# A change to a kernel

A Trainium2 kernel in raw Bass. Each change is traced through the code before it is run; then its result is given, and at the end why.

## The inputs

The reference program's inputs, by name, type and shape:

~~~text
L0_attn_a_x: float32 [1, 1024, 512]
L0_attn_a_wq: float32 [512, 512]
L0_attn_a_wk: float32 [512, 512]
L0_attn_a_wv: float32 [512, 512]
L0_attn_a_wo: float32 [512, 512]
L0_attn_b_Wq: float32 [4096, 512]
L0_attn_b_Wk: float32 [1024, 512]
L0_attn_b_Wv: float32 [1024, 512]
L0_attn_b_Wo: float32 [512, 4096]
L0_attn_b_q_norm_w: float32 [128]
L0_attn_b_k_norm_w: float32 [128]
L0_ffn_W_base: float32 [512, 512]
L0_ffn_b_base: float32 [512]
L0_ffn_W_router: float32 [8, 512]
L0_ffn_lora_A: float32 [8, 16, 512]
L0_ffn_lora_B: float32 [8, 512, 16]
~~~

## The kernel

This version passes the check below. Parts that the changes do not touch are left out, as marked.

~~~python
from contextlib import ExitStack
import numpy as np
import concourse.bass as bass
from concourse import mybir
F32 = mybir.dt.float32
F32R = mybir.dt.float32r
BF16 = mybir.dt.bfloat16
# ... lines 8 to 13 stand in the diff
NT = T // P
KC = C // P
W = 512
LN_EPS = 1e-5
# ... lines 18 to 24 stand in the diff
NE, NR = 8, 16
ER = NE * NR
SCALING = 32.0 / 16.0
NEG = -1e30
SLIDE = T - P
def key_groups(i):
    return [(0, min(4, i + 1))] + ([(4, i - 3)] if i >= 4 else [])
def key_spans(i):
    w = P * (i + 1)
# ... lines 34 to 43 stand in the diff
    pe.matmul(out, lh, rl, start=False, stop=False)
    return pe.matmul(out, ll, rh, start=False, stop=stop)
def start_at_one(nc, semaphores):
    with nc.Block() as block:
        @block.sync
        def _(sp):
            for s in semaphores:
                sp.sem_inc(s, 1)
def layer_norm_block(nc, ctx, tag, x, xt_h, xt_l, weights, const, ps):
    def sem(name):
        return ctx.enter_context(nc.semaphore(f"{tag}_{name}"))
    with ExitStack() as own:
        def sb(name, shape, dt=F32):
            return own.enter_context(nc.sbuf_tensor(f"{tag}_{name}", shape, dt))
        stats = sb("stats", [P, NT, 6])
        mean_var = sb("mean_var", [P, NT, 2])
        var_eps = sb("var_eps", [P, NT])
# ... lines 61 to 67 stand in the diff
        var_ready = sem("var_ready")
        rstd_ready = sem("rstd_ready")
        xn_ready = sem("xn_ready")
        transposed = sem("transposed")
        high_done = sem("high_done")
        low_done = sem("low_done")
        block = own.enter_context(nc.Block())
# ... lines 75 to 81 stand in the diff
                dve.bn_stats(stats[:, i, :], x[:, i, :]).then_inc(stats_done, 1)
            for i in range(NT):
                dve.wait_ge(stats_done, i + 1)
                dve.bn_aggr(mean_var[:, i, :], stats[:, i, :]).then_inc(stats_done, 1)
            dve.wait_ge(stats_done, 2 * NT)
            dve.tensor_scalar(var_eps[:, :], mean_var[:, :, 1], LN_EPS, None, ALU.add).then_inc(var_ready, 1)
            dve.wait_ge(rstd_ready, 1)
            for i in range(NT + 1):
                if i < NT:
                    if i >= 2:
                        dve.wait_ge(transposed, i - 1)
                    dve.tensor_scalar(xn[:, i % 2, :], x[:, i, :], mean_var[:, i, 0:1], rstd[:, i:i + 1],
                                      ALU.subtract, ALU.mult).then_inc(xn_ready, 1)
                if i >= 1:
                    j = i - 1
                    dve.wait_ge(high_done, j + 1)
                    dve.tensor_tensor(xt_l[:, :, j * P:(j + 1) * P],
                                      ps[:, 4 + j % 2, :].rearrange("p (k t) -> p k t", k=KC),
                                      xt_h[:, :, j * P:(j + 1) * P].bitcast(F32), ALU.subtract).then_inc(low_done, 1)
        @block.gpsimd
        def _(pool):
            pool.wait_ge(var_ready, 1)
            pool.tensor_tensor(rstd[:, :], var_eps[:, :], const["neg_half"][:, 0:NT], ALU.pow).then_inc(rstd_ready, 1)
            for k, (_, high, low) in enumerate(weights):
                pool.wait_ge(w_high, k + 1)
                pool.tensor_tensor(low, raw[k][:, :], high.bitcast(F32), ALU.subtract).then_inc(w_low, 1)
        @block.tensor
        def _(pe):
            for i in range(NT):
                pe.wait_ge(xn_ready, i + 1)
                if i >= 2:
                    pe.wait_ge(low_done, i - 1)
                for k in range(KC):
                    last = pe.transpose(ps[:, 4 + i % 2, k * P:(k + 1) * P], xn[:, i % 2, k * P:(k + 1) * P],
                                        const["ident"][:, :])
# ... lines 117 to 124 stand in the diff
                act.copy(xt_h[:, :, i * P:(i + 1) * P],
                         ps[:, 4 + i % 2, :].rearrange("p (k t) -> p k t", k=KC)).then_inc(high_done, 1)
def rotary_projection_block(nc, ctx, xt_h, xt_l, w_h, w_l, v_all, const, ps, parts_dram):
    def sem(name):
        return ctx.enter_context(nc.semaphore(f"pa_{name}"))
    with ExitStack() as own:
        def sb(name, shape, dt=F32):
            return own.enter_context(nc.sbuf_tensor(f"pa_{name}", shape, dt))
        prod = sb("prod", [P, 2, 4, C // 2])
        rot = sb("rot", [P, 2, 2 * C])
        part = sb("part", [P, 2, 3, 2 * C], BF16)
        stage = sb("stage", [P, 2, 3, 2 * KC, 2 * P], BF16)
# ... lines 137 to 146 left out
        stored = [sem(f"stored{b}") for b in range(2)]
        block = own.enter_context(nc.Block())
        @block.sync
        def _(sp):
# ... lines 151 to 160 stand in the diff
                if i >= 2:
                    pe.wait_ge(rot_done, i - 1)
                    pe.wait_ge(v_done, i - 1)
                cols = slice(i * P, (i + 1) * P)
                for k in range(KC):
                    for n in range(3):
                        last = three_pass(pe, ps[:, 3 * (i % 2) + n, :], (xt_h[:, k, cols], xt_l[:, k, cols]),
                                          (w_h[:, k, n * C:(n + 1) * C], w_l[:, k, n * C:(n + 1) * C]),
                                          k == 0, k == KC - 1)
                last.then_inc(projected, 1)
            def turn(i):
                pe.wait_ge(low_done, i + 1)
                for a in range(3):
                    n = 3 * i + a
                    if n >= 2:
                        pe.wait_ge(staged, n - 1)
                    for m in range(2 * KC):
                        last = pe.transpose(ps[:, 6 + n % 2, m * 64:(m + 1) * 64].bitcast(BF16),
                                            part[:, i % 2, a, m * P:(m + 1) * P], const["ident_bf"][:, :])
                    last.then_inc(transposed, 1)
            for i in range(NT + 1):
                if i < NT:
                    project(i)
                if i >= 1:
                    turn(i - 1)
        @block.scalar
        def _(act):
            for i in range(NT):
# ... lines 189 to 191 left out
                for n in range(2):
                    odd = ps[:, 3 * (i % 2) + n, :].rearrange("p (m two) -> p m two", two=2)[:, :, 1]
                    for f in range(2):
                        last = act.activation(prod[:, i % 2, 2 * n + f, :], odd, ACT.Copy,
                                              scale=const["trig"][:, i, 2 * (1 - n) + 1 - f:2 * (1 - n) + 2 - f])
                last.then_inc(prod_done, 1)
                act.copy(v_all[:, i, :], ps[:, 3 * (i % 2) + 2, :]).then_inc(v_done, 1)
# ... lines 199 to 201 left out
                act.copy(part[:, i % 2, 0, :], rot[:, i % 2, :]).then_inc(high_done, 1)
                act.wait_ge(rest1_done, i + 1)
                act.copy(part[:, i % 2, 1, :], rot[:, i % 2, :]).then_inc(mid_done, 1)
        @block.vector
        def _(dve):
            def take(i):
                for a in range(3):
# ... lines 209 to 215 stand in the diff
            for i in range(NT):
                dve.wait_ge(prod_done, i + 1)
                if i >= 2:
                    dve.wait_ge(low_done, i - 1)
                for n in range(2):
                    even = ps[:, 3 * (i % 2) + n, :].rearrange("p (m two) -> p m two", two=2)[:, :, 0]
                    out = rot[:, i % 2, n * C:(n + 1) * C].rearrange("p (m two) -> p m two", two=2)
                    cos = const["trig"][:, i, 2 * (1 - n):2 * (1 - n) + 1]
                    sin = const["trig"][:, i, 2 * (1 - n) + 1:2 * (1 - n) + 2]
                    dve.scalar_tensor_tensor(out[:, :, 0], even, cos, prod[:, i % 2, 2 * n, :], ALU.mult, ALU.subtract)
                    last = dve.scalar_tensor_tensor(out[:, :, 1], even, sin, prod[:, i % 2, 2 * n + 1, :],
                                                    ALU.mult, ALU.add)
                last.then_inc(rot_done, 1)
# ... lines 229 to 231 left out
                dve.tensor_tensor(rot[:, i % 2, :], rot[:, i % 2, :], part[:, i % 2, 0, :],
                                  ALU.subtract).then_inc(rest1_done, 1)
                dve.wait_ge(mid_done, i + 1)
# ... lines 235 to 272 stand in the diff
        recip_done = sem("recip_done")
# ... lines 274 to 321 stand in the diff
        @block.gpsimd
        def _(pool):
# ... lines 324 to 336 stand in the diff
                pool.tensor_copy(wo_h[:, k, :], wo_raw[:, k % 2, :]).then_inc(wo_high, 1)
                pool.wait_ge(wo_high, k + 1)
                pool.tensor_tensor(wo_l[:, k, :], wo_raw[:, k % 2, :], wo_h[:, k, :].bitcast(F32),
# ... lines 340 to 445 stand in the diff
def rotary_output_block(nc, ctx, x, o_all, w_h, w_l, const, ps):
    def sem(name):
        return ctx.enter_context(nc.semaphore(f"ro_{name}"))
    with ExitStack() as own:
        def sb(name, shape, dt=F32):
            return own.enter_context(nc.sbuf_tensor(f"ro_{name}", shape, dt))
        ot_h = sb("ot_h", [P, KC, T], F32R)
        ot_l = sb("ot_l", [P, KC, T], F32R)
        turned = sem("turned")
# ... lines 455 to 460 left out
        def _(pe):
            for i in range(NT + 1):
                if i < NT:
                    if i >= 2:
                        pe.wait_ge(low_done, i - 1)
                    for k in range(KC):
                        last = pe.transpose(ps[:, 4 + i % 2, k * P:(k + 1) * P], o_all[:, i, k * P:(k + 1) * P],
                                            const["ident"][:, :])
                    last.then_inc(turned, 1)
                if i >= 1:
# ... lines 471 to 474 left out
                    for k in range(KC):
                        last = three_pass(pe, ps[:, j % 2, :], (ot_h[:, k, j * P:(j + 1) * P], ot_l[:, k, j * P:(j + 1) * P]),
                                          (w_h[:, k, :], w_l[:, k, :]), k == 0, k == KC - 1)
                    last.then_inc(projected, 1)
        @block.scalar
        def _(act):
            for i in range(NT):
                act.wait_ge(turned, i + 1)
                act.copy(ot_h[:, :, i * P:(i + 1) * P],
                         ps[:, 4 + i % 2, :].rearrange("p (k t) -> p k t", k=KC)).then_inc(high_done, 1)
        @block.vector
        def _(dve):
# ... lines 487 to 496 left out
def ffn_block(nc, ctx, tag, x, xt_h, xt_l, w_h, w_l, wb_h, wb_l, const, ps, bias_dram, out_dram=None):
    def sem(name):
        return ctx.enter_context(nc.semaphore(f"{tag}_{name}"))
    N = C + ER + NE
    NA = ER + NE
    with ExitStack() as own:
        def sb(name, shape, dt=F32):
            return own.enter_context(nc.sbuf_tensor(f"{tag}_{name}", shape, dt))
        bias = sb("bias", [P, C])
# ... lines 506 to 524 left out
        turned = sem("turned")
# ... lines 526 to 530 left out
        stored = sem("stored")
        block = own.enter_context(nc.Block())
        @block.sync
        def _(sp):
# ... lines 535 to 541 left out
        def _(pe):
            def cols(i):
                return slice(i * P, (i + 1) * P)
            for i in range(NT):
                if i >= 2:
                    pe.wait_ge(hid_out, i - 1)
                for k in range(KC):
                    last = three_pass(pe, ps[:, 4 + i % 2, 0:NA], (xt_h[:, k, cols(i)], xt_l[:, k, cols(i)]),
# ... lines 550 to 619 left out
def alibi_attention_block(nc, ctx, x, xt_h, xt_l, w_h, w_l, const, ps, wqkv_dram, wo_dram):
    def sem(name):
        return ctx.enter_context(nc.semaphore(f"ab_{name}"))
    U = GB * NT
    NG = groups_before_b(U)
# ... lines 625 to 629 left out
    with ExitStack() as own:
        def sb(name, shape, dt=F32):
            return own.enter_context(nc.sbuf_tensor(f"ab_{name}", shape, dt))
        raw = sb("raw", [P, 2, NW])
# ... lines 634 to 646 left out
        prob = sb("prob", [P, 3, T])
        pt_h = sb("pt_h", [P, 2, NT, PAIR], F32R)
        pt_l = sb("pt_l", [P, 2, NT, PAIR], F32R)
        bias = sb("bias", [P, T])
        neg_max = sb("neg_max", [P, U])
        sums = sb("sums", [P, U])
        recip = sb("recip", [P, U])
        gate = sb("gate", [P, U])
        gate_pool = sb("gate_pool", [P, GB + KC])
        raw_in = [sem(f"raw_in{b}") for b in range(2)]
# ... lines 657 to 669 left out
        scored = sem("scored")
        shifted = sem("shifted")
        exped = sem("exped")
        recip_done = sem("recip_done")
        normed_act = sem("normed_act")
        normed_dve = sem("normed_dve")
        turned = sem("turned")
# ... lines 677 to 679 left out
        mixed = sem("mixed")
# ... lines 681 to 684 left out
        credited = [split, split_high, split_o, projected, squared, ms_ready, rms_ready, v_high, scaled,
                    qk_turned, qk_high, qk_low, bias_ready, scored, shifted, exped, recip_done, normed_act, normed_dve,
                    turned, pt_high, pt_low, mixed, o_high, o_low, out_done, added]
# ... lines 688 to 723 left out
                pool.tensor_tensor(gate_pool[:, n:n + 1], const["neg_half"][:, 0:1], const["neg_half"][:, 0:1], ALU.add)
# ... lines 725 to 727 left out
                    pool.tensor_tensor(rms[:, i, :], ms_eps[:, i, :], const["neg_half"][:, 0:GB + 1], ALU.pow).then_inc(rms_ready, 1)
# ... lines 729 to 773 left out
                def score(v):
                    hh, i = v // NT, v % NT
                    if v == 0:
                        pe.wait_ge(qk_low, 1 + NT * g + NT)
                    if v >= 2:
                        pe.wait_ge(shifted, 1 + U * g + v - 1)
                    for c, (k0, k1) in enumerate(key_spans(i)):
                        k1 = max(k1, k0 + PAIR)
                        last = three_pass(pe, ps[:, 2 * (v % 2) + c, 0:k1 - k0],
                                          (qt_h[:, hh, i * P:(i + 1) * P], qt_l[:, hh, i * P:(i + 1) * P]),
                                          (kt_h[:, k0:k1], kt_l[:, k0:k1]), True, True)
                    last.then_inc(scored, 1)
                def turn(v):
                    if by_act(v):
                        pe.wait_ge(normed_act, 1 + NA * g + normed_by_act(v + 1))
                    else:
                        pe.wait_ge(normed_dve, 1 + ND * g + normed_by_dve(v + 1))
                    for k, (j0, nb) in enumerate(key_groups(v % NT)):
                        n = groups_before_b(v) + k
                        if n >= 3:
                            pe.wait_ge(pt_low, 1 + NG * g + n - 2)
                        for j in range(nb):
                            last = pe.transpose(ps[:, 4 + n % 3, j * P:(j + 1) * P],
                                                prob[:, v % 3, (j0 + j) * P:(j0 + j + 1) * P], const["ident"][:, :])
                        last.then_inc(turned, 1)
                def mix(job, part):
                    pair = job % 4
                    if part == 0:
                        pe.wait_ge(pt_low, 1 + NG * g + groups_before_b(2 * job + 2))
                        if job >= 1:
                            pe.wait_ge(o_low, 1 + JOBS * g + job)
                    for j in range(part * (pair + 1), (part + 1) * (pair + 1)):
                        at = place(pair, j)
                        last = three_pass(pe, ps[:, 7, 0:PAIR], (v_h[:, j, :], v_l[:, j, :]),
                                          (pt_h[:, job % 2, at, :], pt_l[:, job % 2, at, :]),
                                          j == 0, j == 2 * pair + 1)
                    if part == 1:
                        last.then_inc(mixed, 1)
# ... lines 812 to 842 left out
        def _(act):
            with act.Fori(0, KVB) as g:
# ... lines 845 to 862 left out
                for s in range(U + 4):
                    if 0 <= s - 2 < U:
                        v = s - 2
                        job, col = v // 2, (v % 2) * P
                        for k, (j0, nb) in enumerate(key_groups(v % NT)):
# ... lines 868 to 870 left out
                            s0 = place(job % 4, j0)
# ... lines 872 to 878 left out
                    if s < U:
                        w = P * (s % NT + 1)
                        act.wait_ge(shifted, 1 + U * g + s + 1)
                        act.activation(prob[:, s % 3, 0:w], prob[:, s % 3, 0:w], ACT.Exp, bias=neg_max[:, s:s + 1],
                                       scale=-1.0, accum_out=sums[:, s:s + 1]).then_inc(exped, 1)
                    job = finished(s)
# ... lines 885 to 889 left out
        def _(dve):
            for part in (pt_h, pt_l):
                dve.tensor_scalar(part[:, :, NT - 1, 0:P], const["rel"][:, 0:2 * P].rearrange("p (b q) -> p b q", b=2),
                                  0.0, None, ALU.mult).then_inc(zeroed, 1)
            with dve.Fori(0, KVB) as g:
# ... lines 895 to 921 left out
                for s in range(U + 4):
# ... lines 923 to 925 left out
                    if s < U:
# ... lines 927 to 930 left out
                            dve.tensor_scalar(bias[:, :], const["rel"][:, :], const["slopes"][:, bass.ds(g * GB + s // NT, 1)],
                                              None, ALU.mult).then_inc(bias_ready, 1)
# ... lines 933 to 936 left out
                        dve.tensor_tensor_reduce(out=prob[:, s % 3, 0:w],
# ... lines 938 to 940 left out
                                                 accum_out=neg_max[:, s:s + 1]).then_inc(shifted, 1)
                    if 0 <= s - 1 < U:
                        v = s - 1
                        w = P * (v % NT + 1)
                        if not by_act(v):
                            dve.wait_ge(recip_done, 1 + U * g + v + 1)
                            dve.tensor_scalar(prob[:, v % 3, 0:w], prob[:, v % 3, 0:w], recip[:, v:v + 1], None,
                                              ALU.mult).then_inc(normed_dve, 1)
                    if 0 <= s - 2 < U:
                        v = s - 2
                        job, col = v // 2, (v % 2) * P
                        for k, (j0, nb) in enumerate(key_groups(v % NT)):
                            n = groups_before_b(v) + k
                            s0 = place(job % 4, j0)
                            dve.wait_ge(pt_high, 1 + NG * g + n + 1)
                            dve.tensor_tensor(pt_l[:, job % 2, s0:s0 + nb, col:col + P],
                                              ps[:, 4 + n % 3, 0:nb * P].rearrange("p (j q) -> p j q", q=P),
                                              pt_h[:, job % 2, s0:s0 + nb, col:col + P].bitcast(F32),
                                              ALU.subtract).then_inc(pt_low, 1)
                    job = finished(s)
                    if job is not None:
                        at = slice(job % 4 * PAIR, (job % 4 + 1) * PAIR)
                        dve.wait_ge(o_high, 1 + JOBS * g + job + 1)
                        dve.tensor_tensor(qt_l[:, job // 4, at], ps[:, 7, 0:PAIR],
                                          qt_h[:, job // 4, at].bitcast(F32),
                                          ALU.subtract).then_inc(o_low, 1)
                    if s > U:
                        add_out(s - U - 1)
                for i in range(3, NT):
                    add_out(i)
def hybrid_layer_kernel(nc, ins, out_dram):
    with ExitStack() as ctx:
        def sb(name, shape, dt=F32):
            return ctx.enter_context(nc.sbuf_tensor(name, shape, dt))
        x = sb("x", [P, NT, C])
        const = {
            "ident": sb("ident", [P, P]),
            "ident_bf": sb("ident_bf", [P, P], BF16),
            "rel": sb("rel", [P, T]),
            "trig": sb("trig", [P, NT, 4]),
            "slopes": sb("slopes", [P, HB]),
            "iota": sb("iota", [P, NE]),
            "neg_half": sb("neg_half", [P, NT]),
            "w_norm": sb("w_norm", [P, DB]),
# ... lines 985 to 991 stand in the diff
            @block.sync
            def _(sp):
                for i in range(NT):
                    sp.dma_start(x[:, i, :], ins["x"][i * P:(i + 1) * P, :]).then_inc(loaded, 16)
                for name in ("ident", "rel", "trig", "slopes", "iota"):
                    sp.dma_start(const[name][:], ins[name]).then_inc(loaded, 16)
                sp.dma_start(w_norm2[:, :, :], ins["w_norm"].partition_broadcast(P)).then_inc(loaded, 16)
                sp.wait_ge(loaded, 16 * (NT + 6))
            @block.vector
            def _(dve):
                dve.memset(const["neg_half"][:, :], -0.5)
                dve.wait_ge(loaded, 16 * (NT + 6))
                dve.tensor_copy(const["ident_bf"][:, :], const["ident"][:, :])
                dve.scalar_tensor_tensor(const["w_norm"][:, :], w_norm2[:, 0, :], DB ** -0.5, w_norm2[:, 1, :],
                                         ALU.mult, ALU.mult).then_inc(made, 1)
                dve.wait_ge(made, 1)
        def with_xt(tag, w_drams, use):
            with ExitStack() as own:
                xt_h = own.enter_context(nc.sbuf_tensor(f"{tag}_xt_h", [P, KC, T], F32R))
                xt_l = own.enter_context(nc.sbuf_tensor(f"{tag}_xt_l", [P, KC, T], F32R))
                parts, pieces = [], []
                for m, dram in enumerate(w_drams):
                    rows, n = dram.shape
                    high, low = (own.enter_context(nc.sbuf_tensor(f"{tag}_w{m}_{part}", [P, rows // P, n], F32R))
                                 for part in "hl")
                    parts += [high, low]
                    pieces += [(dram[k * P:(k + 1) * P, :], high[:, k, :], low[:, k, :]) for k in range(rows // P)]
                layer_norm_block(nc, ctx, f"{tag}n", x, xt_h, xt_l, pieces, const, ps)
                use(xt_h, xt_l, *parts)
# ... lines 1021 to 1023 left out
        with ExitStack() as rotary:
            v_all = rotary.enter_context(nc.sbuf_tensor("v_all", [P, NT, C], F32))
            with_xt("a", [ins["wa"]], lambda h, l, w_h, w_l: rotary_projection_block(
                nc, ctx, h, l, w_h, w_l, v_all, const, ps, parts_dram))
            o_all = rotary.enter_context(nc.sbuf_tensor("o_all", [P, NT, C], F32))
# ... lines 1029 to 1036 left out
def tables():
    p = np.arange(P, dtype=np.float32)[:, None]
    rel = np.arange(T, dtype=np.float32)[None, :] - np.float32(SLIDE) - p
    rel = np.where(rel > 0, np.float32(NEG), rel).astype(np.float32)
    theta = (np.arange(NT, dtype=np.float32)[None, :] * P + p)
    cos, sin = np.cos(theta), np.sin(theta)
    scale = np.float32(DA ** -0.5)
# ... lines 1044 to 1072 left out
def kernel(**inputs):
# ... lines 1074 to 1077 left out
    ins = {n: nc.dram_tensor(f"in_{n}", a.shape, mybir.dt.from_np(a.dtype), kind="ExternalInput").ap()
# ... lines 1079 to 1083 left out
~~~

## The check

Each version is built for the chip and then run in the instruction-level simulator with its race detector on. The run must end, and the outputs must be finite and agree with the reference within bounds. A version can fail by a data race, a semaphore race, a deadlock, NaN or inf, wrong values, a read of memory that it has not written, or a refusal by the build. The simulator fills memory that was never written with NaN and refuses most reads of bytes that still belong to an earlier tile.

## Change 1, to the kernel above

~~~diff
--- before.py
+++ after.py
@@ -8,6 +8,7 @@
 U32 = mybir.dt.uint32
 ALU = mybir.AluOpType
 ACT = mybir.ActivationFunctionType
+AX = mybir.AxisListType
 P = 128
 T = 1024
 C = 512
@@ -18,7 +19,6 @@
 HA, DA = 32, 16
 GA = 4
 NGA = HA // GA
-SLOTS = 8
 HB, KVB, DB = 32, 8, 128
 GB = HB // KVB
 RMS_EPS = 1e-6
@@ -34,10 +34,6 @@
     return [(0, min(w, W))] + ([(W, w)] if w > W else [])
 def groups_before_b(u):
     return sum(len(key_groups(v % NT)) for v in range(u))
-def unit_a(u):
-    return u // 16, u // 4 % 4, 4 * (u // 16) + u % 4
-def groups_before_a(u):
-    return sum(len(key_groups(unit_a(v)[2])) for v in range(u))
 def three_pass(pe, out, lhs, rhs, start, stop):
     (lh, ll), (rh, rl) = lhs, rhs
     pe.matmul(out, lh, rh, start=start, stop=False)
@@ -61,7 +57,7 @@
         rstd = sb("rstd", [P, NT])
         xn = sb("xn", [P, 2, C])
         raw = [sb(f"raw{k}", [P, src.shape[-1]]) for k, (src, _, _) in enumerate(weights)]
-        raw_in = [sem(f"raw_in{k}") for k in range(len(weights))]
+        raw_in = sem("raw_in")
         w_high = sem("w_high")
         w_low = sem("w_low")
         stats_done = sem("stats_done")
@@ -75,7 +71,7 @@
         @block.sync
         def _(sp):
             for k, (src, _, _) in enumerate(weights):
-                sp.dma_start(raw[k][:, :], src).then_inc(raw_in[k], 16)
+                sp.dma_start(raw[k][:, :], src).then_inc(raw_in, 16)
         @block.vector
         def _(dve):
             for i in range(NT):
@@ -117,8 +113,8 @@
                 last.then_inc(transposed, 1)
         @block.scalar
         def _(act):
+            act.wait_ge(raw_in, 16 * len(weights))
             for k, (_, high, _) in enumerate(weights):
-                act.wait_ge(raw_in[k], 16)
                 act.copy(high, raw[k][:, :]).then_inc(w_high, 1)
             for i in range(NT):
                 act.wait_ge(transposed, i + 1)
@@ -151,10 +147,12 @@
             for h in range(NT // 2):
                 sp.wait_ge(staged, 6 * (h + 1))
                 for a in range(3):
-                    sp.dma_start(parts_dram[a].rearrange("(m p) t -> p m t", p=P)[:, :, 2 * h * P:2 * (h + 1) * P],
-                                 stage[:, h % 2, a, :, :]).then_inc(stored[h % 2], 16)
+                    for n in range(2):
+                        rows = parts_dram[a].rearrange("(n m p) t -> n p m t", n=2, p=P)
+                        sp.dma_start(rows[n, :, 0:KC, 2 * h * P:2 * (h + 1) * P],
+                                     stage[:, h % 2, a, n * KC:(n + 1) * KC, :]).then_inc(stored[h % 2], 16)
             for b in range(2):
-                sp.wait_ge(stored[b], 16 * 3 * (NT // 4))
+                sp.wait_ge(stored[b], 16 * 6 * (NT // 4))
         @block.tensor
         def _(pe):
             def project(i):
@@ -209,7 +207,7 @@
                     n = 3 * i + a
                     dve.wait_ge(transposed, n + 1)
                     if i % 2 == 0 and i >= 4:
-                        dve.wait_ge(stored[i // 2 % 2], 16 * 3 * (i // 4))
+                        dve.wait_ge(stored[i // 2 % 2], 16 * 6 * (i // 4))
                     dve.tensor_copy(stage[:, i // 2 % 2, a, :, (i % 2) * P:(i % 2 + 1) * P],
                                     ps[:, 6 + n % 2, :].bitcast(BF16).rearrange("p (m t) -> p m t", t=P)
                                     ).then_inc(staged, 1)
@@ -235,38 +233,63 @@
                 dve.tensor_tensor(part[:, i % 2, 2, :], rot[:, i % 2, :], part[:, i % 2, 1, :],
                                   ALU.subtract).then_inc(low_done, 1)
             take(NT - 1)
+A_SETS = [("edge", 0, 0), ("rest", 0, 2), ("full", 1, 0), ("full", 1, 2), ("edge", 1, 4), ("rest", 1, 6)]
+A_STEPS = [(k, h) for k, (kind, _, _) in enumerate(A_SETS) for h in (range(0, GA, 2) if kind == "rest" else range(GA))]
+A_SET_END = [max(t for t, (k, _) in enumerate(A_STEPS) if k == n) for n in range(len(A_SETS))]
+A_BODY = 4
+A_PARTS = 3
+A_ROWS = 6 * DA
+def blocks_a(k):
+    kind, _, j = A_SETS[k]
+    return {"edge": [(j, 0, 0), (j + 1, P, W + P), (j + 3, 3 * P, W)],
+            "rest": [(j, 2 * P, 0)],
+            "full": [(j, 0, 0), (j + 1, 0, W)]}[kind]
 def rotary_attention_block(nc, ctx, v_all, o_all, wo_h, wo_l, const, ps, parts_dram, wo_dram):
     def sem(name):
         return ctx.enter_context(nc.semaphore(f"ra_{name}"))
-    U = GA * NT
-    NU = 2 * U
-    NG = groups_before_a(U)
-    HALF = U // 2
+    S = len(A_STEPS)
+    SETS = len(A_SETS)
+    UNITS = GA * NT
+    PIECES = [(hh, i, c, span) for hh in range(GA) for i in range(NT) for c, span in enumerate(key_spans(i))]
+    NP = len(PIECES)
+    LAST_PIECE = 15
+    SPLIT_AT, MAX_AT = 15, 16
+    ROWS = A_ROWS + A_PARTS
+    LINKS = 5
+    FIRST_BANKS = (0, 1, 2, 3, 4, 5)
+    PIECE_BANKS = (4, 5, 7)
+    SHIFT = 4
     with ExitStack() as own:
         def sb(name, shape, dt=F32):
             return own.enter_context(nc.sbuf_tensor(f"ra_{name}", shape, dt))
-        q_st = [sb(f"q_st{b}", [P, GA, T], BF16) for b in range(2)]
-        k_st = [sb(f"k_st{b}", [P, GA, T], BF16) for b in range(2)]
+        q_st = [sb(f"q_st{b}", [P, GA, T], BF16) for b in range(A_BODY)]
+        k_st = [sb(f"k_st{b}", [P, GA, T], BF16) for b in range(A_BODY)]
         v4 = [sb(f"v4{b}", [P, NT, GA, 32]) for b in range(2)]
-        prob = sb("prob", [P, 4, T])
-        pt = sb("pt", [P, GA, 8, W])
-        neg_max = sb("neg_max", [P, NU])
-        mask = sb("mask", [P, T])
+        pt = sb("pt", [P, 3, GA, 2 * W])
+        mask = sb("mask", [P, P], BF16)
+        part_max = sb("part_max", [P, 2, UNITS])
+        row_max = sb("row_max", [P, UNITS])
+        max_rest = sb("max_rest", [P, UNITS])
+        max_part = sb("max_part", [P, A_PARTS, UNITS], BF16)
+        max_rows = sb("max_rows", [P, P], BF16)
         o_rows = sb("o_rows", [P, 2, W])
         recip = sb("recip", [P, 4, GA])
-        gate = sb("gate", [P, NU])
         gate_pool = sb("gate_pool", [P, 2])
         wo_raw = sb("wo_raw", [P, 2, C])
         wo_in = [sem(f"wo_in{k}") for k in range(KC)]
         wo_high = sem("wo_high")
         wo_low = sem("wo_low")
-        loaded = [sem(f"loaded{b}") for b in range(2)]
+        copied = sem("copied")
+        loaded = [sem(f"loaded{b}") for b in range(A_BODY)]
+        max_in = [sem(f"max_in{b}") for b in range(A_BODY)]
+        made = sem("made")
+        piece_scored = sem("piece_scored")
+        piece_max = sem("piece_max")
+        link = sem("link")
+        max_turned = sem("max_turned")
+        max_out = sem("max_out")
         scored = sem("scored")
-        shifted = sem("shifted")
         exped = sem("exped")
-        turned = sem("turned")
-        taken_act = sem("taken_act")
-        taken_dve = sem("taken_dve")
         mixed = sem("mixed")
         rows_out = sem("rows_out")
         rows_turned = sem("rows_turned")
@@ -274,48 +297,56 @@
         heads_out = sem("heads_out")
         v4_zeroed = sem("v4_zeroed")
         v4_ready = sem("v4_ready")
-        mask_ready = sem("mask_ready")
-        credited = [scored, shifted, exped, turned, taken_act, taken_dve, mixed, rows_out, rows_turned,
-                    recip_done, heads_out, v4_ready]
+        credited = [piece_scored, piece_max, link, max_turned, max_out, scored, exped, mixed, rows_out,
+                    rows_turned, recip_done, heads_out, v4_ready]
         start_at_one(nc, credited)
         block = own.enter_context(nc.Block())
-        def unit(v):
-            return (v // U, *unit_a(v % U))
-        def before(v):
-            return NG * (v // U) + groups_before_a(v % U)
-        def of_act(n):
-            return (n + 1) // 2
-        def of_dve(n):
-            return n // 2
-        def slot(half, j):
-            return (j + 4 * half) % 8
-        def take_groups(eng, copy, done, it, v, parity):
-            b, half, hh, i = unit(v)
-            for k, (j0, nb) in enumerate(key_groups(i)):
-                n = before(v) + k
-                if n % 2 != parity:
-                    continue
-                eng.wait_ge(turned, 1 + 2 * NG * it + n + 1)
-                eng.wait_ge(mixed, 1 + 4 * it + 2 * b + (1 if half and j0 else 0))
-                s0 = slot(half, j0)
-                col = (i % 4) * P
-                copy(pt[:, hh, s0:s0 + nb, col:col + P],
-                     ps[:, 4 + n % 2, 0:nb * P].rearrange("p (j q) -> p j q", q=P)).then_inc(done, 1)
+        def count(each, it, g, n):
+            return 1 + A_BODY * each * it + each * g + n
+        def pieces_before(t):
+            total = sum(k1 - k0 + W // 4 for _, _, _, (k0, k1) in PIECES)
+            n, width = 0, 0
+            while n < NP and width * LAST_PIECE < t * total:
+                width += PIECES[n][3][1] - PIECES[n][3][0] + W // 4
+                n += 1
+            return n
+        def jobs_at(tau, lag):
+            return [(g, half) for g in range(A_BODY) for half in range(2)
+                    if S * g + A_SET_END[1 if half == 0 else SETS - 1] + 2 + lag == tau]
         @block.sync
         def _(sp):
+            def load(b, group):
+                rows = [parts_dram[a].rearrange("(n g h d) t -> n g d h t", n=2, g=NGA + 2, h=GA) for a in range(A_PARTS)]
+                for s, (qa, ka) in enumerate(((0, 0), (0, 1), (0, 2), (1, 0), (1, 1), (2, 0))):
+                    at = slice(s * DA, (s + 1) * DA)
+                    for dst, n, a in ((q_st[b], 0, qa), (k_st[b], 1, ka)):
+                        src = rows[a][n, group] if isinstance(group, int) else rows[a][n, bass.ds(group, 1)].squeeze(0)
+                        sp.dma_start(dst[at, :, :], src).then_inc(loaded[b], 16)
             def load_wo(k):
                 sp.dma_start(wo_raw[:, k % 2, :], wo_dram[k * P:(k + 1) * P, :]).then_inc(wo_in[k], 16)
+            def store_max(b):
+                for a in range(A_PARTS):
+                    sp.dma_start(q_st[b][A_ROWS + a:A_ROWS + a + 1, :, :],
+                                 max_rows[a * UNITS:(a + 1) * UNITS, :]).then_inc(max_in[b], 16)
+            load(0, 0)
+            load(1, 1)
             load_wo(0)
             load_wo(1)
-            with sp.Fori(0, NGA // 2) as it:
-                for b in range(2):
-                    sp.wait_ge(scored, 1 + NU * it)
-                    rows = [parts_dram[a].rearrange("(n g h d) t -> n g d h t", n=2, g=NGA, h=GA) for a in range(3)]
-                    for s in range(SLOTS):
-                        at = slice(s * DA, (s + 1) * DA)
-                        for dst, n, a in ((q_st[b], 0, s // 3), (k_st[b], 1, s % 3)):
-                            sp.dma_start(dst[at, :, :], rows[a][n, bass.ds(2 * it + b, 1), :, :, :].squeeze(0)
-                                         ).then_inc(loaded[b], 16)
+            for a in range(A_PARTS):
+                rows = parts_dram[a].rearrange("(n r) t -> n r t", n=2)
+                sp.dma_start(rows[:, C:C + 2 * GA * DA, :], rows[:, 0:2 * GA * DA, :]).then_inc(copied, 16)
+            sp.wait_ge(max_out, 1 + 1)
+            store_max(0)
+            sp.wait_ge(copied, 16 * A_PARTS)
+            with sp.Fori(0, NGA // A_BODY) as it:
+                for g in range(A_BODY):
+                    sp.wait_ge(scored, count(S, it, max(0, g - 1), 0))
+                    load((g + 2) % A_BODY, A_BODY * it + g + 2)
+                    sp.wait_ge(max_out, count(1, it, g + 1, 1))
+                    store_max((g + 1) % A_BODY)
+            for b in range(A_BODY):
+                sp.wait_ge(loaded[b], 16 * 12 * (3 if b < 2 else 2))
+            sp.wait_ge(max_in[0], 16 * A_PARTS * 3)
             for k in range(2, KC):
                 sp.wait_ge(wo_low, k - 1)
                 load_wo(k)
@@ -324,13 +355,13 @@
             for b in range(2):
                 pool.memset(v4[b][:, :, :, DA + 1:32], 0.0).then_inc(v4_zeroed, 1)
                 pool.memset(v4[b][:, :, :, DA:DA + 1], 1.0).then_inc(v4_zeroed, 1)
-            with pool.Fori(0, NGA // 2) as it:
-                for b in range(2):
-                    pool.wait_ge(mixed, 1 + 4 * it)
-                    pool.tensor_tensor(gate_pool[:, b:b + 1], const["neg_half"][:, 0:1], const["neg_half"][:, 0:1],
-                                       ALU.add)
-                    pool.tensor_copy(v4[b][:, :, :, 0:DA],
-                                     v_all[:, :, bass.ds((2 * it + b) * (GA * DA), GA * DA)]
+            with pool.Fori(0, NGA // A_BODY) as it:
+                for g in range(A_BODY):
+                    pool.wait_ge(mixed, count(SETS, it, max(0, g - 1), 0))
+                    pool.tensor_tensor(gate_pool[:, g % 2:g % 2 + 1], const["neg_half"][:, 0:1],
+                                       const["neg_half"][:, 0:1], ALU.add)
+                    pool.tensor_copy(v4[g % 2][:, :, :, 0:DA],
+                                     v_all[:, :, bass.ds((A_BODY * it + g) * (GA * DA), GA * DA)]
                                      .rearrange("p t (h d) -> p t h d", h=GA)).then_inc(v4_ready, 1)
             for k in range(KC):
                 pool.wait_ge(wo_in[k], 16)
@@ -340,106 +371,162 @@
                                    ALU.subtract).then_inc(wo_low, 1)
         @block.tensor
         def _(pe):
-            with pe.Fori(0, NGA // 2) as it:
-                def score(v):
-                    b, half, hh, i = unit(v)
-                    if v % U == 0:
-                        pe.wait_ge(loaded[b], 16 * 2 * SLOTS * (it + 1))
-                    if v == 0:
-                        pe.wait_ge(shifted, 1 + NU * it)
-                    elif v >= 2:
-                        pe.wait_ge(shifted, 1 + NU * it + v - 1)
-                    for c, (k0, k1) in enumerate(key_spans(i)):
-                        last = pe.matmul(ps[:, 2 * (v % 2) + c, 0:k1 - k0], q_st[b][:, hh, i * P:(i + 1) * P],
-                                         k_st[b][:, hh, k0:k1], start=True, stop=True)
-                    last.then_inc(scored, 1)
-                def turn(v):
-                    b, half, hh, i = unit(v)
-                    pe.wait_ge(exped, 1 + NU * it + v + 1)
-                    for k, (j0, nb) in enumerate(key_groups(i)):
-                        n = before(v) + k
-                        if n < 2:
-                            pe.wait_ge(taken_dve if n % 2 else taken_act, 1 + NG * it)
-                        else:
-                            pe.wait_ge(taken_dve if n % 2 else taken_act, 1 + NG * it + n // 2)
-                        for j in range(nb):
-                            last = pe.transpose(ps[:, 4 + n % 2, j * P:(j + 1) * P],
-                                                prob[:, v % 4, (j0 + j) * P:(j0 + j + 1) * P], const["ident"][:, :])
-                        last.then_inc(turned, 1)
-                def mix(job):
-                    b, half = job // 2, job % 2
-                    n = before(HALF * (job + 1))
-                    pe.wait_ge(taken_act, 1 + NG * it + of_act(n))
-                    pe.wait_ge(taken_dve, 1 + NG * it + of_dve(n))
-                    pe.wait_ge(rows_out, 1 + 4 * it + job)
-                    pe.wait_ge(v4_ready, 1 + 2 * it + b + 1)
-                    nj = 4 * half + 4
-                    for j in range(nj):
-                        off = max(0, (j - 4 * half) * P)
-                        for hh in range(GA):
-                            last = pe.matmul(ps[32 * hh:32 * hh + 32, 6, off:W], v4[b][:, j, hh, :],
-                                             pt[:, hh, slot(half, j), off:W], start=(j == 0), stop=(j == nj - 1))
+            def piece(it, g, n, banks=PIECE_BANKS):
+                hh, i, c, (k0, k1) = PIECES[n]
+                b = g % A_BODY
+                if n == 0:
+                    pe.wait_ge(loaded[b], 16 * 12 * (it + 1 + g // A_BODY))
+                pe.wait_ge(piece_max, count(NP, it, g, n + 1 - len(banks)) if n >= len(banks) or g else 1)
+                if n == 0:
+                    pe.wait_ge(max_out, count(1, it, g, 0))
+                out = ps[:, banks[n % len(banks)], 0:k1 - k0]
+                last_span = k1 == P * (i + 1)
+                last = pe.matmul(out, q_st[b][0:A_ROWS, hh, i * P:(i + 1) * P], k_st[b][0:A_ROWS, hh, k0:k1],
+                                 start=True, stop=not last_span)
+                if last_span:
+                    last = pe.matmul(out[:, k1 - k0 - P:k1 - k0], const["ident_bf"][:, :], mask[:, :],
+                                     start=False, stop=True)
+                last.then_inc(piece_scored, 1)
+            def turn_max(it, g):
+                pe.wait_ge(link, count(LINKS, it, g, LINKS))
+                pe.transpose(ps[0:A_PARTS * UNITS, 4, 0:P // 2].bitcast(BF16), max_part[:, :, :].rearrange("p a u -> p (a u)"),
+                             const["ident_bf"][:, :]).then_inc(max_turned, 1)
+            def score(it, tau):
+                g, t = tau // S, tau % S
+                k, h = A_STEPS[t]
+                kind, half, _ = A_SETS[k]
+                if t == 0:
+                    pe.wait_ge(max_in[g], 16 * A_PARTS * (it + 1))
+                pe.wait_ge(exped, 1 + A_BODY * S * it + max(0, tau - 1))
+                for m in range(2 if kind == "rest" else 1):
+                    for j, q0, col in blocks_a(k):
+                        n = W - q0
+                        own_keys = kind != "full"
+                        bank, col = 2 * (t % 2) + (m if kind == "rest" else col // W), col % W
+                        out = ps[:, bank, col:col + n]
+                        last = pe.matmul(out, k_st[g][0:ROWS, h + m, j * P:(j + 1) * P],
+                                         q_st[g][0:ROWS, h + m, half * W + q0:(half + 1) * W],
+                                         start=True, stop=not own_keys)
+                        if own_keys:
+                            last = pe.matmul(out[:, 0:P], mask[:, :], const["ident_bf"][:, :], start=False, stop=True)
+                last.then_inc(scored, 1)
+            def mix(it, g, k, n):
+                kind, half, _ = A_SETS[k]
+                j, q0, col = blocks_a(k)[n]
+                if n == 0:
+                    pe.wait_ge(exped, count(S, it, g, A_SET_END[k] + 1))
+                if j == 0:
+                    pe.wait_ge(heads_out, count(2, it, g, half))
+                if k == 0 and n == 0:
+                    pe.wait_ge(v4_ready, count(1, it, g, 1))
+                for hh in range(GA):
+                    last = pe.matmul(ps[32 * hh:32 * hh + 32, 6, q0:W], v4[g % 2][:, j, hh, :],
+                                     pt[:, k % 3, hh, col:col + W - q0], start=j == 0, stop=kind == "rest")
+                if n == len(blocks_a(k)) - 1:
                     last.then_inc(mixed, 1)
-                def turn_rows(job):
-                    pe.wait_ge(rows_out, 1 + 4 * it + job + 1)
-                    pe.wait_ge(heads_out, 1 + 4 * it + job)
-                    for t in range(4):
-                        last = pe.transpose(ps[:, 7, t * P:(t + 1) * P], o_rows[:, job % 2, t * P:(t + 1) * P],
-                                            const["ident"][:, :])
-                    last.then_inc(rows_turned, 1)
-                for s in range(NU + 4):
-                    if s < NU:
-                        score(s)
-                    if 0 <= s - 2 < NU:
-                        turn(s - 2)
-                    if s >= 18 and (s - 18) % HALF == 0:
-                        mix((s - 18) // HALF)
-                    if s >= 19 and (s - 19) % HALF == 0:
-                        turn_rows((s - 19) // HALF)
+            def turn_rows(it, g, half):
+                job = 2 * g + half
+                pe.wait_ge(rows_out, count(2, it, g, half + 1))
+                for t in range(4):
+                    last = pe.transpose(ps[:, 6, t * P:(t + 1) * P], o_rows[:, job % 2, t * P:(t + 1) * P],
+                                        const["ident"][:, :])
+                last.then_inc(rows_turned, 1)
+            pe.wait_ge(made, 2)
+            pe.wait_ge(v4_zeroed, 4)
+            for n in range(NP):
+                piece(0, 0, n, FIRST_BANKS)
+            turn_max(0, 0)
+            for n in range(pieces_before(SHIFT)):
+                piece(0, 1, n, PIECE_BANKS)
+            pe.wait_ge(made, A_BODY + 2)
+            with pe.Fori(0, NGA // A_BODY) as it:
+                for tau in range(A_BODY * S + 3):
+                    g, t = tau // S, tau % S
+                    if g < A_BODY:
+                        score(it, tau)
+                    for gg in range(A_BODY):
+                        for k in range(SETS):
+                            n = tau - (S * gg + A_SET_END[k] + 2)
+                            if 0 <= n < len(blocks_a(k)):
+                                mix(it, gg, k, n)
+                    if g < A_BODY:
+                        g, t = (tau + SHIFT) // S, (tau + SHIFT) % S
+                        for n in range(pieces_before(t), pieces_before(t + 1)):
+                            piece(it, g + 1, n)
+                        if t == MAX_AT:
+                            turn_max(it, g + 1)
+                    for gg, half in jobs_at(tau, 1):
+                        turn_rows(it, gg, half)
         @block.scalar
         def _(act):
-            with act.Fori(0, NGA // 2) as it:
-                for s in range(NU + 4):
-                    if s < NU:
-                        i = unit(s)[3]
-                        w = P * (i + 1)
-                        act.wait_ge(shifted, 1 + NU * it + s + 1)
-                        act.activation(prob[:, s % 4, 0:w], prob[:, s % 4, 0:w], ACT.Exp,
-                                       bias=neg_max[:, s:s + 1], scale=-1.0).then_inc(exped, 1)
-                    if 0 <= s - 2 < NU:
-                        take_groups(act, act.copy, taken_act, it, s - 2, 0)
-                    if s >= 18 and (s - 18) % HALF == 0:
-                        job = (s - 18) // HALF
-                        act.wait_ge(mixed, 1 + 4 * it + job + 1)
-                        act.copy(o_rows[:, job % 2, :], ps[:, 6, :]).then_inc(rows_out, 1)
+            with act.Fori(0, NGA // A_BODY) as it:
+                for tau in range(A_BODY * S + 3):
+                    g, t = tau // S, tau % S
+                    if g < A_BODY:
+                        k, h = A_STEPS[t]
+                        act.wait_ge(scored, count(S, it, g, t + 1))
+                        act.wait_ge(mixed, 1 + A_BODY * SETS * it + max(0, SETS * g + k - 2))
+                        pair = ps[:, 2 * (t % 2):2 * (t % 2) + 2, :]
+                        if A_SETS[k][0] == "rest":
+                            act.activation(pt[:, k % 3, h:h + 2, 0:W // 2], pair[:, :, 0:W // 2], ACT.Exp).then_inc(exped, 1)
+                        else:
+                            act.activation(pt[:, k % 3, h, :], pair.rearrange("p a b -> p (a b)"), ACT.Exp).then_inc(exped, 1)
+                    for gg, half in jobs_at(tau, 0):
+                        act.wait_ge(mixed, count(SETS, it, gg, 2 if half == 0 else SETS))
+                        act.copy(o_rows[:, half, :], ps[:, 6, :]).then_inc(rows_out, 1)
         @block.vector
         def _(dve):
-            dve.tensor_scalar(mask[:, :], const["rel"][:, :], 0.5 * NEG, NEG, ALU.is_le, ALU.mult).then_inc(mask_ready, 1)
-            dve.wait_ge(mask_ready, 1)
-            dve.wait_ge(v4_zeroed, 4)
-            with dve.Fori(0, NGA // 2) as it:
-                for s in range(NU + 4):
-                    if s < NU:
-                        i = unit(s)[3]
-                        w = P * (i + 1)
-                        dve.wait_ge(scored, 1 + NU * it + s + 1)
-                        dve.wait_ge(turned, 1 + 2 * NG * it + (before(s - 3) if s >= 4 else 0))
-                        dve.memset(gate[:, s:s + 1], 0.0)
-                        dve.tensor_tensor_reduce(out=prob[:, s % 4, 0:w],
-                                                 in0=ps[:, 2 * (s % 2):2 * (s % 2) + 2, :].rearrange("p a b -> p (a b)")[:, 0:w],
-                                                 in1=mask[:, SLIDE - i * P:T], scale=-1.0, scalar=3e38,
-                                                 op0=ALU.add, op1=ALU.min,
-                                                 accum_out=neg_max[:, s:s + 1]).then_inc(shifted, 1)
-                    if 0 <= s - 2 < NU:
-                        take_groups(dve, dve.tensor_copy, taken_dve, it, s - 2, 1)
-                    if s >= 19 and (s - 19) % HALF == 0:
-                        job = (s - 19) // HALF
-                        b, half = job // 2, job % 2
-                        dve.wait_ge(rows_turned, 1 + 4 * it + job + 1)
-                        tok = ps[:, 7, :].rearrange("p (t h d) -> p t h d", t=4, h=GA)
+            def max_of_piece(it, g, n, banks=PIECE_BANKS):
+                hh, i, c, (k0, k1) = PIECES[n]
+                u = hh * NT + i
+                dve.wait_ge(piece_scored, count(NP, it, g, n + 1))
+                dve.tensor_reduce(part_max[:, c, u:u + 1], ps[:, banks[n % len(banks)], 0:k1 - k0], AX.X, ALU.max).then_inc(piece_max, 1)
+            def split_max(it, g):
+                dve.wait_ge(piece_max, count(NP, it, g, NP))
+                dve.tensor_tensor(row_max[:, :], part_max[:, 0, :], part_max[:, 1, :], ALU.max).then_inc(link, 1)
+                dve.wait_ge(link, count(LINKS, it, g, 1))
+                dve.tensor_scalar(max_part[:, 0, :], row_max[:, :], -1.0, None, ALU.mult).then_inc(link, 1)
+                dve.wait_ge(link, count(LINKS, it, g, 2))
+                dve.scalar_tensor_tensor(max_rest[:, :], row_max[:, :], -1.0, max_part[:, 0, :],
+                                         ALU.mult, ALU.subtract).then_inc(link, 1)
+                dve.wait_ge(link, count(LINKS, it, g, 3))
+                dve.tensor_copy(max_part[:, 1, :], max_rest[:, :]).then_inc(link, 1)
+                dve.wait_ge(link, count(LINKS, it, g, 4))
+                dve.tensor_tensor(max_part[:, 2, :], max_rest[:, :], max_part[:, 1, :], ALU.subtract).then_inc(link, 1)
+            def take_max(it, g):
+                dve.wait_ge(max_turned, count(1, it, g, 1))
+                if g:
+                    dve.wait_ge(max_in[g - 1], 16 * A_PARTS * (it + 1))
+                dve.tensor_copy(max_rows[0:A_PARTS * UNITS, :], ps[0:A_PARTS * UNITS, 4, 0:P // 2].bitcast(BF16)
+                                ).then_inc(max_out, 1)
+            dve.memset(part_max[:, 1, :], -3e38).then_inc(made, 1)
+            dve.tensor_scalar(mask[:, :], const["rel"][:, SLIDE:SLIDE + P], 0.5 * NEG, NEG, ALU.is_le, ALU.mult).then_inc(made, 1)
+            dve.wait_ge(made, 2)
+            for n in range(NP):
+                max_of_piece(0, 0, n, FIRST_BANKS)
+            split_max(0, 0)
+            take_max(0, 0)
+            for n in range(pieces_before(SHIFT)):
+                max_of_piece(0, 1, n, PIECE_BANKS)
+            for b in range(A_BODY):
+                dve.memset(k_st[b][A_ROWS:ROWS, :, :], 1.0).then_inc(made, 1)
+            with dve.Fori(0, NGA // A_BODY) as it:
+                for tau in range(A_BODY * S + 3):
+                    g, t = tau // S, tau % S
+                    if g < A_BODY:
+                        g, t = (tau + SHIFT) // S, (tau + SHIFT) % S
+                        for n in range(pieces_before(t), pieces_before(t + 1)):
+                            max_of_piece(it, g + 1, n)
+                        if t == SPLIT_AT:
+                            split_max(it, g + 1)
+                        if t == MAX_AT:
+                            take_max(it, g + 1)
+                    for gg, half in jobs_at(tau, 1):
+                        dve.wait_ge(rows_turned, count(2, it, gg, half + 1))
+                        tok = ps[:, 6, :].rearrange("p (t h d) -> p t h d", t=4, h=GA)
                         dve.reciprocal(recip[:, :, :], tok[:, :, :, DA]).then_inc(recip_done, 1)
-                        dve.wait_ge(recip_done, 1 + 4 * it + job + 1)
-                        dst = o_all[:, 4 * half:4 * half + 4, bass.ds((2 * it + b) * (GA * DA), GA * DA)]
+                        dve.wait_ge(recip_done, count(2, it, gg, half + 1))
+                        dst = o_all[:, 4 * half:4 * half + 4, bass.ds((A_BODY * it + gg) * (GA * DA), GA * DA)]
                         dve.tensor_tensor(dst.rearrange("p t (h d) -> p t h d", h=GA), tok[:, :, :, 0:DA],
                                           recip[:, :, :].unsqueeze(3).to_broadcast([P, 4, GA, DA]),
                                           ALU.mult).then_inc(heads_out, 1)
@@ -985,7 +1072,7 @@
         }
         w_norm2 = sb("w_norm2", [P, 2, DB])
         ps = ctx.enter_context(nc.psum_tensor("ps", [P, 8, W], F32))
-        parts_dram = [nc.dram_tensor(f"parts{a}", [2 * C, T], BF16, kind="Internal").ap() for a in range(3)]
+        parts_dram = [nc.dram_tensor(f"parts{a}", [2 * (C + 2 * GA * DA), T], BF16, kind="Internal").ap() for a in range(3)]
         loaded = ctx.enter_context(nc.semaphore("const_loaded"))
         made = ctx.enter_context(nc.semaphore("const_made"))
         with nc.Block() as block:
~~~

### Trace

**Step 1, hunks in order.**
- `AX` added. `SLOTS`, `unit_a` and `groups_before_a` removed.
- Layer norm: the `raw_in` list becomes one semaphore, and the scalar engine waits once for the total.
- Projection: each store splits in two by `n`, with counts 3 to 6.
- Attention: new schedule tables, four `q_st`/`k_st` buffers, `pt` [P,3,4,1024], bf16 `mask`, max buffers, new semaphores.
- Sync: load, row copies, `store_max`. Pool: `v4` per group.
- Tensor: `piece`, `turn_max`, `score`, `mix`, `turn_rows`, on banks 0-7.
- Scalar: exp straight into `pt`, copies of bank 6. Vector: piece maxima, split, head division.
- `parts_dram` grows to 1280 rows.

**Step 2, layer norm.** Could a partial sum meet the wait? `act.wait_ge(raw_in, 16 * len(weights))` equals everything ever added, so it means all landed. Pool reads `raw[k]` after `w_high`, which follows that wait.

**Step 3, parts layout.** Rows are 2*(512+128)=1280. The store view `(n m p)` has m=5 and writes 0:4. The load view has g=10, 64 rows per group. Rows 512:640 are filled from 0:128, making groups 8 and 9 copies of 0 and 1. The last load is `A_BODY * it + g + 2` = 4+3+2 = 9, in range. `sp.wait_ge(copied, 48)` precedes the loop; the two earlier loads touch groups 0 and 1 only. Stage reuse: at i=4, `stored[0]`>=96 is six stores, all of h=0.

**Step 4, load buffers.** One load is 12 DMAs, 192. Does a load overwrite a buffer being scored? S=4+2+4+4+4+2=20.
- g=0 and 1 fill buffers 2 and 3 after `scored`>=1+80it: the prior trip is done.
- g=2 fills buffer 0 after 1+80it+20: group 0 is scored.
- g=3 fills buffer 1 after +40.

Piece waits: group 4 needs `loaded[0]`>=192*(it+2), met by the g=2 load. Group 5 is the same on buffer 1. The final waits are 3 and 2 loads; they match. No following load can help a wait pass early, since each next load waits on scores that come after the earlier pieces.

**Step 5, maxima prologue.** NP: each head has 4+8=12 spans, so 48. Pieces use six banks; n=6 waits `piece_max`>=2, so piece 0 was read. Group 1 piece 0 takes bank 4 and waits only for 47, while piece 46 of group 0 was also in bank 4. Is that a conflict? `turn_max(0, 0)` stands between; it waits `link`>=6, which follows all 48 maxima, and piece 0 also waits `max_out`>=2. Closed. Within the loop 48%3=0, so bank 4 last held piece 45, and 46 reads are waited for.

**Step 6, max chain.** `part_max[:, 1, :]` is set to -3e38, so the rows with i<4 are defined. Each op of `split_max` waits the previous `link`. `max_part` is overwritten only after `take_max`, which waited `max_turned`. `max_rows` is overwritten after `max_in[g-1]`>=48*(it+1): for g=1, it=1 that is 96, from the prologue and it=0 g=3. The transpose is 128x96 bf16 to 96x128, unit step, even count, the form in which the Trainium skill's PSUM page says each element lands at its own address. The values are -max in three bf16 parts.

`store_max` moves [32,128] into [1,4,1024]. Both hold 4096 elements, and u=hh*8+i gives the right order. Whether the builder insists on equal shapes is not shown; no printed line refuses it.

**Step 7, SP and max counts.** The SP wait is `count(1, it, g + 1, 1)`=1+4it+g+2. At it=0, g=0 it needs 3: the credit, group 0, group 1. At g=3, it=1 it needs 10: credit 1, prologue 1, eight takes. Met. `max_in[0]` ends at 144, as waited.

**Step 8, score.** Rows are 96+3=99. The `k_st` ones rows are written by vector memsets from partition 96; tensor waits `made`>=6, that is 2+4. `q_st` rows 96-98 wait on `max_in[g]`. Edge set: j covers bank 0 cols 0:512; j+1 covers bank 1 cols 128:512; j+3 covers bank 1 cols 0:128. The j+3 start clears bits of all bank 1, but the j+1 group has already received its mask, so nothing is lost. The mask matmul gives mask[q,key] transposed onto the diagonal. All 1024 columns that exp reads are written; for rest sets only 0:256 are written and read. Bank reuse: `exped`>=1+80it+tau-1 covers tau-2.

**Step 9, pt and mix.** Set ends are 3,5,9,13,17,19; mixes start at 5,7,11,15,19,21. At tau 7, set 0's third block precedes set 1. Set G writes slot G%3 after `mixed`>=1+G-2, so set G-3 is finished. Set 3 starts at tau 10 and needs the mix of tau 7: no cycle. Half 0 takes keys 0,1,3,2; half 1 takes 0-3,4,5,7,6. `start=j == 0` comes first each time with q0=0, so the bits are cleared over all four quadrants.

**Step 10, bank 6.** Mix, scalar copy, row transposes and vector reads share it. The copy waits `mixed`; the transposes wait `rows_out`; vector waits `rows_turned`; the next j=0 mix waits `heads_out`. Half 0: tau 7, copy, turn at 8, next mix at 11. Half 1 of group 3: copy at 81, turn at 82, inside range(83). `o_rows` reuse follows later mixes on the same tensor queue. `recip` is rewritten only after `rows_turned`, itself behind the previous `heads_out`.

**Step 11, v4.** Group g reuses g-2; at g=2 the wait is `mixed`>=1+24it+6. Tensor waits `v4_zeroed`>=4 for the ones and zeros, and `v4_ready` per group.

**Step 12, deadlock order.** `take_max` of group 1 falls at tau 12, the split at 11. PE's `turn_max` needs `link`; vector reaches the split after the heads of tau 8, which need only PE's tau 8. Piece shift: tau 76-79 run group 5 pieces 0 to `pieces_before(4)`, and the next trip starts from there with the same counts. Pieces end at t=14, before the split at 15.

**Step 13, space and names.** `q_st`/`k_st` add 32 KiB; `prob` and `pt` free 16 plus 16, `mask` nearly 4; no real growth. Removed names are not used in printed lines. `tensor_reduce(..., AX.X, ALU.max)` argument order is not shown elsewhere. Reading two PSUM banks in one instruction is allowed by the Trainium skill's advanced details page.

**Step 14, weighing.** No fault was found. The riskiest new access is group 1's first piece in bank 4 after six-bank pieces, closed by `pe.wait_ge(max_out, count(1, it, g, 0))`. Residual doubt lies in the `store_max` shapes and unseen builder rules. The forecast is a pass.

Verdict before the run: it passes the check (chance of passing: 85 in 100).

### Result

The version passed the check.

## Why change 1 passed

A near version failed with a data race:

~~~text
RaceCondition: Serialization hazard (Pool instruction with Q7 core 0 writing SBUF partitions 96-111 then Pool instruction with Q7 core 6 writing SBUF partitions 96-111): the earlier instruction is Pool instruction #14 and engine Pool is only synchronized with Pool instructions through #10 when the current instruction issues; two Q7 cores both reading, or both writing, the same 16 SBUF partitions at the same time can corrupt data and hang the Pool engine (seen on trn2 hardware). Make the Pool engine wait for the earlier instruction's completion before it issues the current one.
Earlier instruction:
[cut]
~~~

From that version to this one (the hunks that bear on the fault; 10 others are left out):

~~~diff
--- before.py
+++ after.py
@@ -351,6 +353,4 @@
         @block.gpsimd
         def _(pool):
-            for b in range(A_BODY):
-                pool.memset(k_st[b][A_ROWS:ROWS, :, :], 1.0).then_inc(v4_zeroed, 1)
             for b in range(2):
                 pool.memset(v4[b][:, :, :, DA + 1:32], 0.0).then_inc(v4_zeroed, 1)
@@ -411,30 +411,33 @@
                             last = pe.matmul(out[:, 0:P], mask[:, :], const["ident_bf"][:, :], start=False, stop=True)
                 last.then_inc(scored, 1)
-            def mix(it, g, k):
-                kind, half, j0 = A_SETS[k]
-                pe.wait_ge(exped, count(S, it, g, A_SET_END[k] + 1))
-                first = j0 == 0 and kind != "rest"
-                if first:
-                    pe.wait_ge(rows_out, count(2, it, g, half))
-                if k == 0:
+            def mix(it, g, k, n):
+                kind, half, _ = A_SETS[k]
+                j, q0, col = blocks_a(k)[n]
+                if n == 0:
+                    pe.wait_ge(exped, count(S, it, g, A_SET_END[k] + 1))
+                if j == 0:
+                    pe.wait_ge(heads_out, count(2, it, g, half))
+                if k == 0 and n == 0:
                     pe.wait_ge(v4_ready, count(1, it, g, 1))
-                for j, q0, col in blocks_a(k):
-                    for hh in range(GA):
-                        last = pe.matmul(ps[32 * hh:32 * hh + 32, 6, q0:W], v4[g % 2][:, j, hh, :],
-                                         pt[:, k % 3, hh, col:col + W - q0], start=first and j == 0, stop=kind == "rest")
-                last.then_inc(mixed, 1)
+                for hh in range(GA):
+                    last = pe.matmul(ps[32 * hh:32 * hh + 32, 6, q0:W], v4[g % 2][:, j, hh, :],
+                                     pt[:, k % 3, hh, col:col + W - q0], start=j == 0, stop=kind == "rest")
+                if n == len(blocks_a(k)) - 1:
+                    last.then_inc(mixed, 1)
             def turn_rows(it, g, half):
                 job = 2 * g + half
                 pe.wait_ge(rows_out, count(2, it, g, half + 1))
-                pe.wait_ge(heads_out, count(2, it, g, half))
                 for t in range(4):
-                    last = pe.transpose(ps[:, 7, t * P:(t + 1) * P], o_rows[:, job % 2, t * P:(t + 1) * P],
+                    last = pe.transpose(ps[:, 6, t * P:(t + 1) * P], o_rows[:, job % 2, t * P:(t + 1) * P],
                                         const["ident"][:, :])
                 last.then_inc(rows_turned, 1)
             pe.wait_ge(made, 2)
-            pe.wait_ge(v4_zeroed, A_BODY + 4)
+            pe.wait_ge(v4_zeroed, 4)
             for n in range(NP):
-                piece(0, 0, n)
+                piece(0, 0, n, FIRST_BANKS)
             turn_max(0, 0)
+            for n in range(pieces_before(SHIFT)):
+                piece(0, 1, n, PIECE_BANKS)
+            pe.wait_ge(made, A_BODY + 2)
             with pe.Fori(0, NGA // A_BODY) as it:
                 for tau in range(A_BODY * S + 3):
@@ -498,11 +504,16 @@
             dve.wait_ge(made, 2)
             for n in range(NP):
-                max_of_piece(0, 0, n)
+                max_of_piece(0, 0, n, FIRST_BANKS)
             split_max(0, 0)
             take_max(0, 0)
+            for n in range(pieces_before(SHIFT)):
+                max_of_piece(0, 1, n, PIECE_BANKS)
+            for b in range(A_BODY):
+                dve.memset(k_st[b][A_ROWS:ROWS, :, :], 1.0).then_inc(made, 1)
             with dve.Fori(0, NGA // A_BODY) as it:
                 for tau in range(A_BODY * S + 3):
                     g, t = tau // S, tau % S
                     if g < A_BODY:
+                        g, t = (tau + SHIFT) // S, (tau + SHIFT) % S
                         for n in range(pieces_before(t), pieces_before(t + 1)):
                             max_of_piece(it, g + 1, n)
~~~

The easiest place to break was who fills the ones rows of `k_st`. In this version the Vector engine does it: `dve.memset(k_st[b][A_ROWS:ROWS, :, :], 1.0).then_inc(made, 1)`, ordered before the scores by `pe.wait_ge(made, A_BODY + 2)`.

The near version ran that memset on Pool, just before the `v4` memsets, with no Pool wait between. `A_ROWS` is 6 * 16 = 96 and `ROWS` is 99, so the `k_st` operand starts at partition 96. Cores count from the operand's start, so core 0 takes the block from 96. A `v4` memset starts at partition 0, so core 6 takes 96-111. That matches the message's "Q7 core 0 writing SBUF partitions 96-111 then ... Q7 core 6". The pair is cut off; likely it is the last `k_st` memset, as #14, and the first `v4` memset.

The deciding rule comes from the message: two cores must not write the same 16 partitions at once. Different tensors do not help. The Trainium skill's GPSIMD page adds that consecutive Pool instructions are no barrier between cores, so `then_inc(v4_zeroed, 1)` alone orders nothing on Pool. The printed Pool operands of this block now all start at partition 0, so each core keeps its own partitions.

The trace in hindsight. The pass rested on steps 4 to 12, whose counts recount correctly: 192 per load, bank 4 for piece 46, waits of 47 and 2 for group 1's first piece, 10 for the last `max_out` wait, mixes at 5, 7, 11, 15, 19, 21.

The gap is in steps 8 and 11. Step 8 notes the "vector memsets from partition 96" and their `made` wait, and step 11 checks `v4`, but neither asks how Q7 cores map to partitions, the risk the near version met. Step 14 ranks bank 4 highest; its closing line is sound.

The pass settles step 6's `store_max` shapes and step 13's `tensor_reduce` argument order for build and simulator; a chip was not run.

To carry over. When Pool instructions in a row have operands starting at different partitions, count the Q7 cores from each start and look for two cores both reading, or both writing, the same 16 partitions without a Pool wait or an explicit Pool drain between, even when the tensors differ.
